# A change to a kernel

A Trainium2 kernel in raw Bass. Each change is traced through the code before it is run; then its result is given, and at the end why.

## The inputs

From the reference program:

~~~python
kernel_name = 'mk_adaln_d2_jaxref_r8_f3e6c4'
~~~

The reference program's inputs, by name, type and shape:

~~~text
L0_attn_x: float32 [1, 2048, 256]
L0_attn_Wq: float32 [256, 256]
L0_attn_Wk: float32 [256, 16]
L0_attn_Wv: float32 [256, 16]
L0_attn_Wo: float32 [256, 256]
L0_attn_bo: float32 [256]
L0_ffn_gate_weight: float32 [8, 256]
L0_ffn_wi: float32 [8, 256, 1024]
L0_ffn_wo: float32 [8, 1024, 256]
L0_c: float32 [1, 256]
L0_wmod: float32 [256, 1536]
L1_attn_W_in: float32 [256, 768]
L1_attn_b_in: float32 [768]
L1_attn_W_out: float32 [256, 256]
L1_attn_b_out: float32 [256]
L1_attn_gamma: float32 [256]
L1_attn_beta: float32 [256]
L1_ffn_gate_w: float32 [8, 256]
L1_ffn_w1: float32 [8, 512, 256]
L1_ffn_w2: float32 [8, 256, 512]
L1_ffn_w3: float32 [8, 512, 256]
L1_c: float32 [1, 256]
L1_wmod: float32 [256, 1536]
~~~

## The kernel

This version passes the check below. Parts that the changes do not touch are left out, as marked.

~~~python
import concourse.bass as bass
from concourse import mybir
from contextlib import ExitStack
FP = mybir.dt.float32
BF = mybir.dt.bfloat16
U32 = mybir.dt.uint32
ALU = mybir.AluOpType
ACT = mybir.ActivationFunctionType
AX = mybir.AxisListType
P = 128
T = 2048
D = 256
NT = T // P
KH = D // P
H, HD = 16, 16
GH = 4
NG = H // GH
QC = 512
NC = T // QC
TQ = QC // P
MODS = 6
SA, CA, GA, SB, CB, GB = range(MODS)
# ... lines 23 to 42 left out
    def step(ins):
        count[0] += 1
        ins.then_inc(sem, 1)
        eng.wait_ge(sem, count[0])
# ... lines 47 to 49 left out
def ln_stats(nc, dve, step, k, q, var_ready):
    tiles = range(TQ * q, TQ * (q + 1))
    for i in tiles:
        last = nc.vector.bn_stats(k.stats[:, i, :], k.x[:, i, :])
    step(last)
    for i in tiles:
        last = nc.vector.bn_aggr(k.mv[:, i, :], k.stats[:, i, :])
    step(last)
    nc.vector.tensor_scalar_add(k.var[:, TQ * q:TQ * (q + 1)], k.mv[:, TQ * q:TQ * (q + 1), 1],
                                EPS).then_inc(var_ready, 1)
def ln_tile_stats(nc, dve, step, k, i, var_ready):
    q = i // TQ
    last = nc.vector.bn_stats(k.stats[:, i, :], k.x[:, i, :])
    if i % TQ == TQ - 1:
# ... lines 64 to 67 left out
        nc.vector.tensor_scalar_add(k.var[:, TQ * q:TQ * (q + 1)], k.mv[:, TQ * q:TQ * (q + 1), 1],
                                    EPS).then_inc(var_ready, 1)
def ln_rstd(nc, pool, k, q, var_ready, rstd_ready):
    pool.wait_ge(var_ready, q + 1)
    s = slice(TQ * q, TQ * (q + 1))
    nc.gpsimd.tensor_tensor(k.rstd[:, s], k.var[:, s], k.mhalf[:, s], ALU.pow).then_inc(rstd_ready, 1)
def ln_apply(nc, dve, step, k, q, scale, shift, rstd_ready, h_ready):
    if rstd_ready is not None:
        dve.wait_ge(rstd_ready, q + 1)
    for i in range(TQ * q, TQ * (q + 1)):
        last = nc.vector.tensor_scalar(k.h[:, i, :], k.x[:, i, :], k.mv[:, i, 0:1], k.rstd[:, i:i + 1],
# ... lines 79 to 82 left out
    nc.vector.tensor_tensor(hq, hq, bcast(shift, TQ), ALU.add).then_inc(h_ready, 1)
def ln_bias(nc, dve, k, q, rstd_ready, bias_ready):
    if rstd_ready is not None:
        dve.wait_ge(rstd_ready, q + 1)
    s = slice(TQ * q, TQ * (q + 1))
    nc.vector.scalar_tensor_tensor(k.nbias[:, s], k.mv[:, s, 0], -1.0, k.rstd[:, s],
                                   ALU.mult, ALU.mult).then_inc(bias_ready, 1)
def ln_normal(nc, act, k, q, bias_ready, norm_ready):
    act.wait_ge(bias_ready, q + 1)
    for i in range(TQ * q, TQ * (q + 1)):
        last = nc.scalar.activation(k.h[:, i, :], k.x[:, i, :], ACT.Identity, bias=k.nbias[:, i:i + 1],
                                    scale=k.rstd[:, i:i + 1])
    last.then_inc(norm_ready, 1)
def ln_modulate(nc, dve, step, k, q, scale, shift, norm_ready, h_ready):
# ... lines 97 to 99 left out
    nc.vector.tensor_tensor(hq, hq, bcast(shift, TQ), ALU.add).then_inc(h_ready, 1)
def transpose_quarter(nc, k, src, q, banks):
    out = []
    for half in range(KH):
        for i in range(TQ):
            last = nc.tensor.transpose(banks[half][:, P * i:P * (i + 1)],
# ... lines 106 to 120 stand in the diff
    chunks, pairs = [], []
    for s, (c, g) in enumerate(groups):
        rows = [(hs, qt) for hs in range(GH) for qt in range(TQ * c, TQ * (c + 1))]
        for n, (hs, qt) in enumerate(rows):
            if c >= PAIRED and n % 2 == 0:
                pairs.append([(s,) + row for row in rows[n:n + 2]])
            for ck in range(c >= PAIRED, c + 1):
                chunks.append((s, hs, qt, ck, (len(pairs) - 1, n % 2) if c >= PAIRED and ck == 1 else None))
    start = [min(u for u, (t, kt) in enumerate(units) if t == s) for s in range(len(groups))]
    upto = [sum(ch[0] <= s for ch in chunks) for s in range(len(groups))]
    NU = len(units)
    due = [(-1, PRE)] + [(start[s] - 1 - MARGIN, upto[s]) for s in range(len(groups)) if upto[s] > PRE]
    due.append((NU - 1, len(chunks)))
    issued = [0] * NU
# ... lines 135 to 137 left out
    for u in range(NU - 2, -1, -1):
        issued[u] = max(issued[u], issued[u + 1] - 5)
    ready = [PRE] + issued
    order = (("A", 0), ("A", 1), ("B", 0), ("A", 2), ("B", 1), ("C", 0), ("A", 3), ("B", 2), ("C", 1), ("B", 3),
             ("C", 2), ("C", 3))
# ... lines 143 to 149 stand in the diff
    pre, n = [], 0
    for c in range(NC):
        for count in EARLY.get(c, ()):
# ... lines 153 to 165 stand in the diff
            first_use.setdefault(ch[4][0], min(u for u in range(NU) if issued[u] > n))
    per_unit, halves, k = [], [], 0
    for u in range(NU + 1):
        mine = [("P", n) for n in range(ready[u], ready[u + 1])] if u < NU else []
        first = len(entries)
        entries += mine + extras[u]
        copies = []
        while k < len(pairs) and first_use[k] <= u + 1:
            copies.append(k)
            k += 1
        if u < NU:
            halves += [("E", u, 0), ("E", u, 1)] + [("K", m) for m in copies]
        per_unit.append((list(range(first, first + len(mine))), list(range(first + len(mine), len(entries))), copies))
    assert k == len(pairs)
    return groups, units, chunks, pairs, halves, start, upto, entries, len(pre), per_unit
def phase_front(nc, k, a, sem, sb):
    groups, units, chunks, pairs, halves, start, upto, entries, NPRE, per_unit = front_schedule()
    at = {e: r for r, e in enumerate(entries)}
    place = {e: h for h, e in enumerate(halves)}
    last_of = {c: max(s for s, (cc, g) in enumerate(groups) if cc == c) for c in range(NC)}
    NU, NS = len(units), len(groups)
    diags = {u: n for n, u in enumerate(u for u, (s, kt) in enumerate(units) if kt >= TQ * groups[s][0])}
    last_unit = {start[s + 1] - 1 if s + 1 < NS else NU - 1: s for s in range(NS)}
    NROWDMA = 8
    ctx = ExitStack()
    with ctx:
        sc = [ctx.enter_context(nc.psum_tensor(f"f_s{s}", [P, 2, QC], FP)) for s in range(2)]
        ring = [ctx.enter_context(nc.psum_tensor(f"f_r{s}", [P, QC], FP)) for s in range(RING)]
        ot = ctx.enter_context(nc.psum_tensor("f_o", [P, QC], FP))
        pj = [sc[1][:, 0, :], sc[1][:, 1, :], ot[:, :]]
        wq, wo = sb("wq", [P, KH, D]), sb("wo", [P, KH, D])
        wqd = sb("wq_by_d", [P, KH, D])
        wk1, wk, wv = sb("wk1", [P, KH, HD]), sb("wk_rep", [P, KH, P]), sb("wv", [P, KH, HD])
        bo, kpart = sb("bo", [P, D]), sb("kpart", [P, 4])
# ... lines 200 to 206 stand in the diff
        ks, vaug = sb("ks", [P, T], BF), sb("vaug", [P, NT, 32])
        qs = sb("qs", [P, NC, H, QC], BF)
        minus = sb("minus", [P, 3, P], BF)
        prob = sb("prob", [P, 2, GH, QC])
# ... lines 211 to 219 stand in the diff
        onT = spare[:, 2 * D:4 * D].rearrange("p (s t n) -> p s t n", s=2, t=KH)
        ZW = E * CAP // P * DW // 2
        zeros = wmod[:, 1, :, :].rearrange("p t n -> p (t n)")[:, 0:ZW]
        marks = sb("marks", [P, 3, E * CAP // P], U32)
# ... lines 224 to 233 left out
        q_in = [sem(f"f_q_in{c}") for c in range(NC)]
        q_rest = sem("f_q_rest")
        ring_done, ring_used = sem("f_ring_done"), [sem(f"f_ring_used{b}") for b in range(RING)]
        gates_ready, wo_ready, bias_added = sem("f_gates_ready"), sem("f_wo_ready"), sem("f_bias_added")
        s_done, e_done, masked = sem("f_s_done"), sem("f_e_done"), sem("f_masked")
        pv_done, o_copied = sem("f_pv_done"), sem("f_o_copied")
        rows_ready, rows_in = sem("f_rows_ready"), [sem(f"f_rows_in{s}") for s in range(NS)]
        zero_set, zeroed, marks_set, marked = sem("f_zero_set"), sem("f_zeroed"), sem("f_marks_set"), sem("f_marked")
        var2_ready, rstd2_ready = sem("f_var2_ready"), sem("f_rstd2_ready")
        block = ctx.enter_context(nc.Block())
        def bank(r):
            return ring[r % RING]
        def uses(r):
            return r // RING + 1
        @block.tensor
        def _(pe):
            def free(r):
                if r >= RING:
                    pe.wait_ge(ring_used[r % RING], uses(r) - 1)
            def turn(c):
# ... lines 254 to 256 left out
                for half in range(KH):
                    for i in range(TQ):
                        last = nc.tensor.transpose(sc[0][:, half, P * i:P * (i + 1)],
                                                   xh[:, c % 2, i, P * half:P * (half + 1)], k.ident[:, :])
# ... lines 261 to 269 left out
            def take_away(c, step, j):
                pe.wait_ge(part_done, 9 * c + 3 * step + j + 1)
                piece = ks[:, QC * c:QC * (c + 1)] if j == 2 else parts[:, c % 2, step, j, :]
                nc.tensor.matmul(pj[j], minus[:, 1 + step if j == 2 else 0, :], piece, start=False, stop=True,
                                 skip_group_check=True).then_inc(pj_done, 1)
            def vals(r, c):
                free(r)
                pe.wait_ge(hT_ready, 2 * c + 2)
                for i in range(TQ):
                    for t in range(KH):
                        last = nc.tensor.matmul(bank(r)[:, HD * i:HD * (i + 1)], hT[:, c % 2, t, P * i:P * (i + 1)],
                                                wv[:, t, :], start=(t == 0), stop=(t == KH - 1))
# ... lines 282 to 292 stand in the diff
                c, g = groups[s]
                pe.wait_ge(part_done, 9 * (c + 1))
                pe.wait_ge(q_in[c], 16 * QLOADS)
                if c == 0 and g:
                    pe.wait_ge(q_rest, 16 * QLOADS)
            def maxima_product(dst, s, hs, qt, ck, w):
                c, g = groups[s]
                for j in range(4):
                    q0 = P * (qt % TQ) + 32 * j
                    last = nc.tensor.matmul(dst[32 * j:32 * (j + 1), :], qs[0:KROWS, c, GH * g + hs, q0:q0 + 32],
                                            ks[0:KROWS, QC * ck:QC * ck + w], start=True, stop=True,
# ... lines 304 to 308 left out
            def first_pass(r, n):
# ... lines 310 to 312 left out
                w = (qt % TQ + 1) * P if diag else QC
                free(r)
                if n == 0 or chunks[n - 1][0] != s:
                    queries(s)
# ... lines 317 to 325 stand in the diff
                ra = at[("A", i)]
                pe.wait_ge(ring_used[ra % RING], uses(ra))
                for t in range(KH):
                    last = nc.tensor.transpose(bank(r)[:, P * t:P * (t + 1)], on[:, i % 2, P * t:P * (t + 1)], k.ident[:, :])
                last.then_inc(ring_done, 1)
            def out_project(r, i):
                free(r)
                rb = at[("B", i)]
                pe.wait_ge(ring_used[rb % RING], uses(rb))
                pe.wait_ge(wo_ready, 2)
                for t in range(KH):
                    last = nc.tensor.matmul(bank(r)[:, 0:D], onT[:, i % 2, t, :], wo[:, t, :],
                                            start=(t == 0), stop=(t == KH - 1))
                last.then_inc(ring_done, 1)
            def entry(r):
                kind, n = entries[r]
                {"V": vals, "M": mod_rows, "P": first_pass, "A": out_turn, "B": norm_turn, "C": out_project}[kind](r, n)
            def scores(u, pair):
# ... lines 344 to 348 left out
                for i in range(2):
                    for j in range(4):
                        k0 = P * kt + 32 * j
                        last = nc.tensor.matmul(sc[h % 2][32 * j:32 * (j + 1), i, off:QC], ks[0:KALL, k0:k0 + 32],
                                                qs[0:KALL, c, GH * g + 2 * pair + i, off:QC],
                                                start=True, stop=True, tile_position=(0, 32 * j))
                last.then_inc(s_done, 1)
            def values(u):
# ... lines 357 to 363 left out
                if kt == 0 and s:
                    pe.wait_ge(o_copied, s)
                for j in range(GH):
                    last = nc.tensor.matmul(ot[32 * j:32 * (j + 1), off:QC], vaug[:, kt, :],
                                            prob[:, u % 2, j, off:QC], start=(kt == 0), stop=(kt == TQ * (c + 1) - 1),
# ... lines 369 to 372 left out
            for m in range(2):
                for half in range(KH):
                    for t in range(KH):
                        last = nc.tensor.matmul(ot[:, 2 * m + half:2 * m + half + 1],
                                                wmod[:, 0, t, D * m + P * half:D * m + P * (half + 1)],
# ... lines 378 to 404 left out
            for r in range(at[("V", NC - 1)] + 1, NPRE):
                entry(r)
            pe.wait_ge(part_done, 9 * NC)
            for u, (s, kt) in enumerate(units):
                mine, more, copies = per_unit[u]
# ... lines 410 to 421 left out
            values(NU - 1)
            for r in per_unit[NU][1]:
                entry(r)
        @block.scalar
        def _(act):
# ... lines 427 to 430 left out
            nc.scalar.activation(silu_c[:, :, :, :].rearrange("p l t n -> p (l t) n"),
                                 last_bcast(c_col[:, :, :].rearrange("p l t -> p (l t)"), P),
                                 ACT.Silu).then_inc(silu_done, 1)
            def copy_turned(c):
                if c >= 2:
                    act.wait_ge(ring_done, at[("V", c - 2)] + 1)
# ... lines 437 to 440 left out
            def piece(c, step, j):
                act.wait_ge(pj_done, 9 * c + 3 * step + j + 1)
                if j == 2:
                    nc.scalar.activation(ks[:, QC * c:QC * (c + 1)], pj[2], ACT.Identity, bias=kpart[:, 3:4],
                                         scale=kpart[:, 0:1]).then_inc(part_done, 1)
                else:
                    if c >= 2:
# ... lines 448 to 457 stand in the diff
                               bank(r)[:, 0:D]).then_inc(ring_used[r % RING], 1)
            def entry(r):
                kind, n = entries[r]
                if kind == "M":
                    copy_mod(r, n)
                if kind == "B":
                    copy_norm(r, n)
            def copy_out(s):
# ... lines 466 to 472 stand in the diff
                               wq[:, t, :].rearrange("p (h d) -> p d h", d=HD)).then_inc(wqd_ready, 1)
            act.wait_ge(col_ready, 2)
            act.wait_ge(const_in, 16 * 2)
            copy_turned(0)
            for c in range(NC):
                for j in range(3):
                    piece(c, 0, j)
                if c + 1 < NC:
                    copy_turned(c + 1)
                for step in range(1, 3):
                    for j in range(3):
                        piece(c, step, j)
            for r in range(NPRE):
                entry(r)
            for u, (s, kt) in enumerate(units):
# ... lines 488 to 491 left out
                for pair in range(2):
                    h = place[("E", u, pair)]
                    act.wait_ge(s_done, h + 1)
                    nc.scalar.activation(prob[:, u % 2, 2 * pair:2 * pair + 2, off:QC], sc[h % 2][:, :, off:QC],
# ... lines 496 to 498 left out
                for r in per_unit[u][0] + per_unit[u][1]:
                    entry(r)
            copy_out(NS - 1)
            for r in per_unit[NU][1]:
                entry(r)
        @block.vector
        def _(dve):
# ... lines 506 to 509 left out
            def normal(c):
# ... lines 511 to 513 left out
                for i in range(TQ):
                    n = TQ * c + i
                    last = nc.vector.tensor_scalar(xh[:, c % 2, i, :], k.x[:, n, :], k.mv[:, n, 0:1], k.rstd[:, n:n + 1],
                                                   ALU.subtract, ALU.mult)
                last.then_inc(xh_ready, 1)
            def copy_v(r, c):
# ... lines 520 to 537 stand in the diff
                t = qt % TQ
                w = (t + 1) * P if ck == c else QC
                dve.wait_ge(ring_done, r + 1)
                if ck == c:
                    nc.vector.tensor_tensor_reduce(unread[:, r % RING, 0:w], bank(r)[:, 0:w], causal[:, QC - w:QC], 1.0, NEG,
                                                   ALU.add, ALU.max, mpart[:, s % 2, hs, t, ck:ck + 1]).then_inc(ring_used[r % RING], 1)
                else:
                    nc.vector.reduce_max(mpart[:, s % 2, hs, t, ck:ck + 1], bank(r)[:, 0:w], AX.X).then_inc(ring_used[r % RING], 1)
                if n + 1 == upto[s]:
                    for m in range(max(0, r - RING + 1), r + 1):
                        dve.wait_ge(ring_used[m % RING], uses(m))
# ... lines 549 to 553 left out
            def normalise(r, i):
                dve.wait_ge(ring_done, r + 1)
                heads = bank(r)[:, :].rearrange("p (h d) -> p h d", d=32)
                step(nc.vector.reciprocal(inv[:, i % 2, :], heads[:, :, HD]))
                nc.vector.tensor_tensor(on[:, i % 2, :].rearrange("p (h d) -> p h d", d=HD), heads[:, :, 0:HD],
                                        last_bcast(inv[:, i % 2, :], HD), ALU.mult).then_inc(ring_used[r % RING], 1)
            def add_out(r, i):
                dve.wait_ge(ring_done, r + 1)
                dve.wait_ge(bias_added, i // TQ + 1)
                nc.vector.tensor_tensor(k.x[:, i, :], k.x[:, i, :], bank(r)[:, 0:D], ALU.add).then_inc(ring_used[r % RING], 1)
                dve.wait_ge(ring_used[r % RING], uses(r))
                ln_tile_stats(nc, dve, step, k, i, var2_ready)
            def entry(r):
                kind, n = entries[r]
# ... lines 568 to 571 left out
                if kind == "A":
                    normalise(r, n)
                if kind == "C":
# ... lines 575 to 582 left out
            nc.vector.tensor_copy(modcol[:, 0, :], ot[:, 0:KH]).then_inc(col_ready, 1)
            nc.vector.tensor_scalar_add(modcol[:, 1, :], ot[:, KH:2 * KH], 1.0).then_inc(col_ready, 1)
            normal(1)
            stats(2)
            stats(3)
            normal(2)
            normal(3)
            dve.wait_ge(causal_set, 2)
# ... lines 591 to 598 stand in the diff
                entry(r)
            dve.wait_ge(rstd2_ready, NC)
        @block.sync
        def _(sp):
            for layer, col in enumerate((a.L0_c, a.L1_c)):
                sp.dma_start(c_col[:, layer, :], col.rearrange("a (t p) -> p (a t)", p=P),
                             allow_slow_non_contiguous=True).then_inc(c_in, 16)
            wm = [w.rearrange("(t p) n -> p t n", p=P) for w in (a.L0_wmod, a.L1_wmod)]
            sp.dma_start(wmod[:, 0, :, 0:512], wm[0][:, :, 0:512]).then_inc(wmod_in[0], 16)
# ... lines 608 to 612 left out
            sp.dma_start(wmod[:, 0, :, 512:MODS * D], wm[0][:, :, 512:MODS * D]).then_inc(wmod_in[1], 16)
            sp.dma_start(wmod[:, 1, :, :], wm[1]).then_inc(wmod_in[2], 16)
# ... lines 615 to 619 left out
            def load_queries(c, h0, h1, landed):
                for part in range(3):
                    sp.wait_ge(spilled[part], 16 * (c + 1))
                src = k.q_dram[c, :, :, :].rearrange("s (d h) n -> (s d) (h n)", d=HD)[:, QC * h0:QC * h1]
                dst = qs[:, c, :, :].rearrange("r h n -> r (h n)")[:, QC * h0:QC * h1]
                for row, count in ((0, 3 * HD), (3 * HD, 3 * HD), (6 * HD, HD)):
                    sp.dma_start(dst[row:row + count, :], src[0:count, :]).then_inc(landed, 16)
# ... lines 627 to 632 left out
                            .rearrange("o h (t b r) -> o (h t) b r", b=4, r=32)[:, :, b, :]
                        sp.dma_start(dst, m2t[32 * b + NT * part:32 * b + NT * (part + 1), s, :]).then_inc(rows_in[s], 16)
            spill(0)
            load_queries(0, 0, GH, q_in[0])
# ... lines 637 to 645 stand in the diff
                    sp.wait_ge(zero_set, 1)
                    flat = k.disp[0:E * CAP, :].rearrange("(p r) d -> p (r d)", p=P)
                    for half in range(2):
                        sp.dma_start(flat[:, ZW * half:ZW * (half + 1)], zeros[:, :]).then_inc(zeroed, 16)
                if s == 6:
                    sp.wait_ge(zeroed, 16 * 2)
                    sp.wait_ge(marks_set, 3)
                    side = k.disp[0:E * CAP, D:DW].rearrange("(p r) (n two) -> p r n two", p=P, two=2)
                    with nc.allow_non_contiguous_dma(reason="7680 numbers, off the critical path"):
                        for n in range(3):
                            sp.dma_start(side[:, :, n, 0], marks[:, n, :].bitcast(FP)).then_inc(marked, 16)
            sp.wait_ge(marked, 16 * 3)
        @block.gpsimd
        def _(pool):
            step = stepper(pool, pool_step, [0])
            nc.gpsimd.memset(k.mhalf[:, :], -0.5).then_inc(half_set, 1)
            step(nc.gpsimd.memset(k.ident[:, :], 0.0))
            nc.gpsimd.affine_select(out=k.ident[:, :], in_=k.ident[:, :], compare_op=ALU.not_equal, fill=1.0,
                                    base=0, pattern=[[-1, P]], channel_multiplier=1).then_inc(ident_set, 1)
            pool.wait_ge(half_set, 1)
            ln_rstd(nc, pool, k, 0, var1_ready, rstd1_ready)
            pool.wait_ge(ident_set, 1)
            pool.wait_ge(const_in, 16 * 2)
            nc.gpsimd.tensor_scalar(minus[:, 0, :], k.ident[:, :], -1.0, None, ALU.mult).then_inc(minus_set, 1)
            for n in range(1, 3):
                nc.gpsimd.tensor_scalar(minus[:, n, :], k.ident[:, :], kpart[:, n:n + 1], None, ALU.mult).then_inc(minus_set, 1)
            for c in range(1, NC):
                ln_rstd(nc, pool, k, c, var1_ready, rstd1_ready)
# ... lines 674 to 676 left out
            nc.gpsimd.memset(causal[:, :], 0.0).then_inc(causal_set, 1)
            pool.wait_ge(causal_set, 1)
            nc.gpsimd.affine_select(out=causal[:, QC - P:QC], in_=causal[:, QC - P:QC], compare_op=ALU.is_ge, fill=NEG,
                                    base=0, pattern=[[-1, P]], channel_multiplier=1).then_inc(causal_set, 1)
# ... lines 681 to 693 stand in the diff
                pool.wait_ge(xh_ready, NC)
                for t in range(KH):
                    nc.gpsimd.tensor_tensor(wo[:, t, :], wo[:, t, :], k.mod[:, 0, GA, :], ALU.mult).then_inc(wo_ready, 1)
                nc.gpsimd.tensor_tensor(bo[:, :], bo[:, :], k.mod[:, 0, GA, :], ALU.mult).then_inc(done, 1)
# ... lines 698 to 718 stand in the diff
                        pool.wait_ge(e_done, place[("E", u, pair)] + 1)
# ... lines 720 to 727 stand in the diff
    sp.dma_start(k.wo_e[:, s, :, :], a.L0_ffn_wo[e, :, :].rearrange("(t p) n -> p t n", p=P)).then_inc(k.w_in0[s], 16)
MIX_LOADS = 8
def load_mix(sp, k, a):
# ... lines 731 to 740 left out
def phase_router(nc, k, a, sem, layer, gate_w):
    ctx = ExitStack()
    L = f"r{layer}_"
    with ctx:
        def sb(name, shape, dt=FP):
            return ctx.enter_context(nc.sbuf_tensor(L + name, shape, dt))
        rows = Named()
        rows.x, rows.mv, rows.rstd, rows.nbias, rows.h = k.x, k.mv, k.rstd, k.nbias, k.h
        if layer == 0:
# ... lines 750 to 754 left out
        tp = [[ctx.enter_context(nc.psum_tensor(f"{L}tp{s}{t}", [P, QC], FP)) for t in range(KH)] for s in range(2)]
# ... lines 756 to 759 left out
        hT = sb("hT", [P, 2, KH, QC]) if layer == 0 else k.hT1[:, :].rearrange("p (s t n) -> p s t n", s=2, t=KH)
        plT = ctx.enter_context(nc.psum_tensor(L + "plT", [P, QC], FP))
        lT = sb("lT", [P, 2, QC])
# ... lines 763 to 927 left out
        def _(act):
# ... lines 929 to 936 left out
            def copy_logit(q):
# ... lines 938 to 940 left out
                nc.scalar.copy(lT[0:E, q % 2, :], plT[0:E, :]).then_inc(lT_ready, 1)
            for q in range(NC):
                if q >= 2:
                    act.wait_ge(lT_done, q - 1)
                for half in range(KH):
                    act.wait_ge(tp_done, 2 * q + half + 1)
                    nc.scalar.copy(hT[:, q % 2, half, :], tp[q % 2][half][:, :]).then_inc(hT_ready, 1)
# ... lines 948 to 964 left out
        def _(dve):
# ... lines 966 to 975 left out
            dve.wait_ge(iota_ready, 3 if layer == 0 else 6)
# ... lines 977 to 1009 left out
            if layer == 0:
                step(ts(tmp[1][:, :, :], rank[:, :, :], float(CAP), None, ALU.is_lt))
                step(tt(tmp[1][:, :, :], tmp[1][:, :, :], one_hot[0][:, :, :], ALU.mult))
                kept = small[0]
# ... lines 1014 to 1023 left out
            else:
# ... lines 1025 to 1045 left out
                dve.sem_inc(inv_ready, 1)
# ... lines 1047 to 1120 left out
def phase_experts0(nc, k, a, sem):
# ... lines 1122 to 1124 left out
    with ctx:
# ... lines 1126 to 1143 left out
        o_copied = sem("p5_o_copied")
# ... lines 1145 to 1170 left out
        def _(pe):
# ... lines 1172 to 1181 left out
            def expert(i, s, more):
# ... lines 1183 to 1194 left out
                for r, (r0, rn) in enumerate(RT):
                    b = (3 * s + r) % 2
                    pe.wait_ge(o_copied, e * 3 + r + 1)
# ... lines 1198 to 1215 left out
        def _(act):
            act.sem_inc(gelu_done, 2)
            with act.Fori(0, E // 2) as i:
                for s in range(2):
# ... lines 1220 to 1222 left out
                    nc.scalar.copy(rowsT[:, s, 1, :], pt[1][:, :]).then_inc(rowsT_ready, 1)
# ... lines 1224 to 1227 left out
        def _(dve):
            dve.sem_inc(o_copied, 2)
            def pair(i, first):
                for s in range(2):
# ... lines 1232 to 1234 left out
                    for r, (r0, rn) in enumerate(RT):
                        dve.wait_ge(o_done, e * 3 + r + 1)
                        if rn == P:
                            nc.vector.scalar_tensor_tensor(outr[:, s, r, :], po[(3 * s + r) % 2][:, :],
                                                           rows[:, s, r, D + 1:D + 2], k.mod[:, 0, GB, :],
                                                           ALU.mult, ALU.mult).then_inc(o_copied, 1)
                        else:
                            nc.vector.scalar_tensor_tensor(outr[:, s, r, 0:P], po[(3 * s + r) % 2][:, 0:P],
                                                           side[:, s, 1:2], gb2[:, :],
                                                           ALU.mult, ALU.mult).then_inc(o_copied, 1)
            for t in range(KH):
                rn = RT[2][1]
                nc.vector.tensor_copy(gb2[rn * t:rn * (t + 1), :],
                                      k.mod[rn * t:rn * (t + 1), 0, GB, P * t:P * (t + 1)]).then_inc(gb_ready, 1)
# ... lines 1249 to 1253 left out
        def _(pool):
            for e in range(E):
                s = e % 2
                for r, (r0, rn) in enumerate(RT):
                    pool.wait_ge(o_copied, e * 3 + r + 1 + 2)
                    if rn == P:
                        nc.gpsimd.indirect_dma_start(
                            out=k.sum0, out_offset=bass.IndirectOffsetOnAxis(ap=rows[:, s, r, D:D + 1].bitcast(U32), axis=0),
                            in_=outr[:, s, r, :], in_offset=None, compute_op=ALU.add).then_inc(stored[s], 16)
                    else:
                        nc.gpsimd.indirect_dma_start(
                            out=halves, out_offset=bass.IndirectOffsetOnAxis(ap=side[:, s, 0:1].bitcast(U32), axis=0),
                            in_=outr[:, s, r, 0:P], in_offset=None, compute_op=ALU.add).then_inc(stored[s], 16)
            for s in range(2):
                pool.wait_ge(stored[s], 16 * STORES * (E // 2))
def phase_mix(nc, k, a, sem):
    ctx = ExitStack()
    with ctx:
        def sb(name, shape, dt=FP):
            return ctx.enter_context(nc.sbuf_tensor("m_" + name, shape, dt))
        def ps(name, shape):
            return ctx.enter_context(nc.psum_tensor("m_" + name, shape, FP))
# ... lines 1276 to 1299 left out
        A = sb("A", [P, KH])
# ... lines 1301 to 1303 left out
        rstd2 = sb("rstd2", [P, NT])
# ... lines 1305 to 1307 left out
        inner.var, inner.rstd, inner.mhalf, inner.nbias = var2, rstd2, k.mhalf, nbias2
        x_in = [sem(f"m_x_in{q}") for q in range(NC)]
        var_ready, rstd_ready = sem("m_var_ready"), sem("m_rstd_ready")
        var2_ready, rstd2_ready = sem("m_var2_ready"), sem("m_rstd2_ready")
# ... lines 1312 to 1335 left out
        def _(pool):
# ... lines 1337 to 1349 left out
            def token_weights(q):
                pool.wait_ge(norm_ready, 2 * TQ * (q + 1))
                s = slice(TQ * q, TQ * (q + 1))
                nc.gpsimd.tensor_tensor(inv_n[:, s, :].rearrange("p i s -> p (i s)"),
                                        norm2[:, s, :].rearrange("p i s -> p (i s)"),
                                        k.mhalf[:, 0:2 * TQ], ALU.pow).then_inc(inv_ready, 1)
                pool.wait_ge(inv_ready, q + 1)
                nc.gpsimd.tensor_tensor(w_tok[:, s, 0], inv_n[:, s, 0], inv_n[:, s, 1], ALU.mult).then_inc(w_ready, 1)
            def add_gated(q):
# ... lines 1359 to 1362 left out
                nc.gpsimd.tensor_tensor(quarter(k.x, q), quarter(k.x, q), quarter(k.h, q), ALU.add).then_inc(hb_ready, 1)
# ... lines 1364 to 1385 left out
        def _(dve):
# ... lines 1387 to 1420 left out
            gate = k.mod[:, 1, GA, :]
# ... lines 1422 to 1445 left out
            for i in range(TQ, NT):
                products(i)
                if i == 2 * TQ - 1:
                    tt(w_out[:, :, :], w_out[:, :, :], bcast(gate, KH), ALU.mult).then_inc(wout_ready, 1)
                    tt(b_out[:, :], b_out[:, :], gate, ALU.mult).then_inc(wout_ready, 1)
# ... lines 1451 to 1464 left out
            nc.vector.tensor_scalar(A[:, :], pAt[:, :], 0.25, 0.5, ALU.mult, ALU.add).then_inc(A_ready, 1)
            dve.wait_ge(A_ready, 1)
            dve.wait_ge(wout_ready, 3)
            nc.vector.tensor_scalar(w_sc[:, 0, :], w_out[:, 0, :], A[:, 0:1], None, ALU.mult).then_inc(wsc_ready, 1)
# ... lines 1469 to 1471 left out
            tt(b_all[:, :], pbc, b_out[:, :], ALU.add).then_inc(wc_ready, 1)
            dve.wait_ge(wc_ready, 2)
            for i in range(NT):
                if i % TQ == 0:
                    q = i // TQ
                    dve.wait_ge(hb_ready, q + 1)
                    tt(quarter(k.x, q), quarter(k.x, q), bcast(b_all[:, :], TQ), ALU.add).then_inc(sum_ready, 1)
                    dve.wait_ge(sum_ready, q + 1)
                dve.wait_ge(y_done, i + 1)
                tt(k.x[:, i, :], k.x[:, i, :], pk[i % 2][:, :], ALU.add).then_inc(y_used, 1)
# ... lines 1482 to 1488 left out
        def _(act):
# ... lines 1490 to 1511 left out
            nc.scalar.copy(wqT[:, :, :].rearrange("p t n -> p (t n)"), pwc[:, :]).then_inc(wqT_ready, 1)
# ... lines 1513 to 1530 left out
            nc.scalar.activation(w_sc[:, 1, :], w_out[:, 1, :], ACT.Copy, scale=A[:, 1:2]).then_inc(wsc_ready, 1)
# ... lines 1532 to 1601 left out
def phase_experts1(nc, k, a, sem, out):
    FT = F1 // P
    ctx = ExitStack()
    with ctx:
# ... lines 1606 to 1608 left out
        py = [ctx.enter_context(nc.psum_tensor(f"e1_y{s}", [P, D], FP)) for s in range(2)]
# ... lines 1610 to 1697 left out
        def _(act):
            def rows(i, s):
                b = 2 * i + s
                act.wait_ge(t_done, b + 1)
                nc.scalar.copy(xT[:, s, :, :], px[:, :, :]).then_inc(xT_ready, 1)
# ... lines 1703 to 1708 left out
            def gate_weights(i, s):
                e = act.value_load(k.block_expert[0:1, bass.ds(2 * i + s, 1)], min_val=0, max_val=E - 1)
                nc.scalar.copy(wg[:, s, :], k.w1T[:, e, 0, :]).then_inc(wg_ready, 1)
# ... lines 1712 to 1729 left out
        def _(dve):
            def gate(b):
# ... lines 1732 to 1752 left out
            nc.vector.tensor_tensor(w_part[:, :], w_part[:, :], pw[:, 1, :], ALU.add).then_inc(w_step, 1)
            dve.wait_ge(w_step, 2)
            nc.vector.tensor_tensor(w_row[:, :], w_part[:, :], pw[:, 0, :], ALU.add).then_inc(w_step, 1)
# ... lines 1756 to 1774 left out
        def _(pool):
# ... lines 1776 to 1781 left out
            def scatter(b, s):
# ... lines 1783 to 1785 left out
                nc.gpsimd.indirect_dma_start(
                    out=k.sum1, out_offset=bass.IndirectOffsetOnAxis(ap=k.row_of[:, b:b + 1], axis=0),
                    in_=y[:, s, :], in_offset=None, compute_op=ALU.add).then_inc(stored[s], 16)
# ... lines 1789 to 1823 left out
def build(nc, a, out, upto=99):
    ctx = ExitStack()
    with ctx:
        def sem(name):
            return ctx.enter_context(nc.semaphore(name))
        early = []
        def early_sem(name):
            early.append(nc.alloc_semaphore(name=name))
            return early[-1]
        def sbuf(stack, name, shape, dt=FP):
            return stack.enter_context(nc.sbuf_tensor("k_" + name, shape, dt))
# ... lines 1835 to 1846 left out
        k.mod = sbuf(ctx, "mod", [P, 2, MODS, D])
        k.mv = sbuf(ctx, "mv", [P, NT, 2])
        k.var = sbuf(ctx, "var", [P, NT])
        k.rstd = sbuf(ctx, "rstd", [P, NT])
        k.mhalf = sbuf(ctx, "mhalf", [P, NT])
        k.weight = sbuf(ctx, "weight", [P, 2, NT])
        k.block_expert = sbuf(ctx, "block_expert", [P, NB], U32)
        k.ident = sbuf(ctx, "ident", [P, P])
        k.ident_bf = sbuf(ctx, "ident_bf", [P, P], BF)
        k.maskq = sbuf(ctx, "maskq", [P, P], BF)
        k.before = sbuf(ctx, "before", [P, P], BF)
# ... lines 1858 to 1932 left out
~~~

## The check

Each version is built for the chip and then run in the instruction-level simulator with its race detector on. The run must end, and the outputs must be finite and agree with the reference within bounds. A version can fail by a data race, a semaphore race, a deadlock, NaN or inf, wrong values, a read of memory that it has not written, or a refusal by the build. The simulator fills memory that was never written with NaN and refuses most reads of bytes that still belong to an earlier tile.

## Change 1, to the kernel above

~~~diff
--- before.py
+++ after.py
@@ -106,15 +106,16 @@
                                        src[:, TQ * q + i, P * half:P * (half + 1)], k.ident[:, :])
         out.append(last)
     return out
-PRE = 44
-EARLY = {2: (2, 2, 2, 1, 1, 1, 1, 1, 1), 3: (3, 3, 3, 2, 2, 2, 2, 2, 2)}
+PRE = 45
+EARLY = {2: (2,) * 9, 3: (3,) * 9}
 MARGIN = 4
+GATE_AT = 8
+MOD_ORDER = [GA, SA, CA, SB, CB, GB] + list(range(MODS, 2 * MODS))
 RING = 3
 QLOADS = 3
 COPIES = 3
 PAIRED = NC
-ORDER = ([(c, 0) for c in range(NC)] + [(NC - 1, g) for g in range(1, NG)]
-         + [(c, g) for c in range(NC - 2, -1, -1) for g in range(1, NG)])
+ORDER = [(c, g) for c in range(NC) for g in range(NG)]
 def front_schedule():
     groups = list(ORDER)
     units = [(s, kt) for s, (c, g) in enumerate(groups) for kt in range(TQ * (c + 1))]
@@ -143,7 +144,7 @@
     extras = {u: [] for u in range(NU + 1)}
     for s, (c, g) in enumerate(groups):
         if (c, g) == [t for t in groups if t[0] == c][-1]:
-            first = min(start[s] + TQ * (c + 1) + 2, NU - len(order) + 1) if c else NU
+            first = (start[4] + 2, start[8] + 2, start[15] - 4, NU)[c]
             for n, (kind, t) in enumerate(order):
                 extras[min(first + n, NU)].append((kind, TQ * c + t))
     entries = []
@@ -153,13 +154,10 @@
             pre += [("P", n + j) for j in range(count)]
             n += count
         pre.append(("V", c))
-    for m in range(PRE - n):
-        pre.append(("P", n + m))
-        if m % 2 == 0 and m // 2 < 6:
-            pre.append(("M", m // 2))
-    assert ("M", 5) in pre
-    for e in pre:
-        entries.append(e)
+    assert n == PRE
+    entries += pre
+    for n, m in enumerate(MOD_ORDER):
+        extras[1 + n].append(("M", m))
     first_use = {}
     for n, ch in enumerate(chunks):
         if ch[4]:
@@ -200,7 +198,7 @@
         c_col, silu_c = sb("c_col", [P, 2, KH]), sb("silu_c", [P, 2, KH, P])
         wmod = sb("wmod", [P, 2, KH, MODS * D])
         modcol = sb("modcol", [P, 2, KH])
-        gate_mag, gate_sgn = sb("gate_mag", [P, 2, D]), sb("gate_sgn", [P, 2, D])
+        gate_mag, gate_sgn = sb("gate_mag", [P, D]), sb("gate_sgn", [P, D])
         xh = k.h[:, 0:2 * TQ, :].rearrange("p (s i) d -> p s i d", s=2)
         hT = k.h[:, 2 * TQ:4 * TQ, :].rearrange("p i d -> p (i d)").rearrange("p (s t n) -> p s t n", s=2, t=KH)
         parts = sb("q_parts", [P, 2, 3, KH, QC], BF)
@@ -211,9 +209,7 @@
         mpart = sb("mpart", [P, 2, GH, TQ, NC])
         mneg, m2, m2t = sb("mneg", [P, GH, TQ]), sb("m2", [P, 2, GH, TQ], BF), sb("m2t", [P, NS, 32], BF)
         causal, unread = sb("causal", [P, QC]), sb("unread", [P, RING, QC], BF)
-        kept = k.h[:, :, :].rearrange("p i d -> p (i d)").rearrange("p (s g n) -> p s g n", s=2, g=NG)
-        own = sb("oT", [P, 2, NG, QC])
-        oT = [own[:, 0], own[:, 1], kept[:, 0], kept[:, 1]]
+        oT = sb("oT", [P, 2, NG, QC])
         spare = wmod[:, 0, :, :].rearrange("p t n -> p (t n)")
         inv = sb("inv_sum", [P, 2, H])
         on = spare[:, 0:2 * D].rearrange("p (s d) -> p s d", s=2)
@@ -282,11 +278,10 @@
                 last.then_inc(ring_done, 1)
             def mod_rows(r, n):
                 free(r)
-                layer, piece = divmod(n, 3)
+                layer, m = divmod(n, MODS)
                 pe.wait_ge(wmod_in[1 + layer], 16)
                 for t in range(KH):
-                    last = nc.tensor.matmul(bank(r)[:, :], silu_c[:, layer, t, :],
-                                            wmod[:, layer, t, 512 * piece:512 * (piece + 1)],
+                    last = nc.tensor.matmul(bank(r)[:, 0:D], silu_c[:, layer, t, :], wmod[:, layer, t, D * m:D * (m + 1)],
                                             start=(t == 0), stop=(t == KH - 1))
                 last.then_inc(ring_done, 1)
             def queries(s):
@@ -317,9 +312,9 @@
                 maxima_product(bank(r)[:, 0:w], s, hs, qt, ck, w).then_inc(ring_done, 1)
             def out_turn(r, i):
                 free(r)
-                pe.wait_ge(o_copied, last_of[i // TQ] + 1)
+                pe.wait_ge(o_copied, NG * (i // TQ) + NG)
                 for g in range(NG):
-                    last = nc.tensor.transpose(bank(r)[:, P * g:P * (g + 1)], oT[i // TQ][:, g, P * (i % TQ):P * (i % TQ + 1)], k.ident[:, :])
+                    last = nc.tensor.transpose(bank(r)[:, P * g:P * (g + 1)], oT[:, i // TQ % 2, g, P * (i % TQ):P * (i % TQ + 1)], k.ident[:, :])
                 last.then_inc(ring_done, 1)
             def norm_turn(r, i):
                 free(r)
@@ -448,10 +443,9 @@
                         act.wait_ge(spilled[step], 16 * (c - 1))
                     nc.scalar.copy(parts[:, c % 2, step, j, :], pj[j]).then_inc(part_done, 1)
             def copy_mod(r, n):
-                layer, third = divmod(n, 3)
+                layer, m = divmod(n, MODS)
                 act.wait_ge(ring_done, r + 1)
-                nc.scalar.copy(k.mod[:, layer, :, :].rearrange("p m d -> p (m d)")[:, 512 * third:512 * (third + 1)],
-                               bank(r)[:, :]).then_inc(ring_used[r % RING], 1)
+                nc.scalar.copy(k.mod[:, layer, m, :], bank(r)[:, 0:D]).then_inc(ring_used[r % RING], 1)
             def copy_norm(r, i):
                 act.wait_ge(ring_done, r + 1)
                 nc.scalar.copy(onT[:, i % 2, :, :].rearrange("p t n -> p (t n)"),
@@ -466,7 +460,9 @@
                 c, g = groups[s]
                 u = max(v for v in last_unit if last_unit[v] == s)
                 act.wait_ge(pv_done, u + 1)
-                nc.scalar.copy(oT[c][:, g, :], ot[:, :]).then_inc(o_copied, 1)
+                if c >= 2 and g == 0:
+                    act.wait_ge(ring_done, at[("A", TQ * (c - 2) + TQ - 1)] + 1)
+                nc.scalar.copy(oT[:, c % 2, g, :], ot[:, :]).then_inc(o_copied, 1)
             act.wait_ge(wq_in, 16 * 3)
             for t in range(KH):
                 nc.scalar.copy(wqd[:, t, :].rearrange("p (d h) -> p d h", d=HD),
@@ -520,18 +516,19 @@
                 dve.wait_ge(ring_done, r + 1)
                 nc.vector.tensor_copy(vaug[:, TQ * c:TQ * (c + 1), 0:HD],
                                       bank(r)[:, 0:TQ * HD].rearrange("p (i d) -> p i d", d=HD)).then_inc(ring_used[r % RING], 1)
-            def gates(layer):
-                for n in range(3):
-                    r = at[("M", 3 * layer + n)]
-                    dve.wait_ge(ring_used[r % RING], uses(r))
-                m = k.mod[:, layer, :, :].rearrange("p (b m) d -> p b m d", b=2)
-                step(nc.vector.tensor_scalar_add(m[:, :, 1, :], m[:, :, 1, :], 1.0))
-                gate = m[:, :, 2, :]
-                step(nc.vector.tensor_scalar(gate_sgn[:, :, :], gate, 0.0, 2.0, ALU.is_ge, ALU.mult))
-                step(nc.vector.scalar_tensor_tensor(gate_mag[:, :, :], gate, -1.0, gate, ALU.mult, ALU.max))
-                step(nc.vector.tensor_scalar_max(gate_mag[:, :, :], gate_mag[:, :, :], 0.25))
-                step(nc.vector.scalar_tensor_tensor(gate, gate_sgn[:, :, :], -1.0, gate_mag[:, :, :], ALU.add, ALU.mult))
-                dve.sem_inc(gates_ready, 1)
+            def have(layer, m):
+                r = at[("M", MODS * layer + m)]
+                dve.wait_ge(ring_used[r % RING], uses(r))
+            def gate_row(layer, m):
+                have(layer, m)
+                gate = k.mod[:, layer, m, :]
+                step(nc.vector.tensor_scalar(gate_sgn[:, :], gate, 0.0, 2.0, ALU.is_ge, ALU.mult))
+                step(nc.vector.scalar_tensor_tensor(gate_mag[:, :], gate, -1.0, gate, ALU.mult, ALU.max))
+                step(nc.vector.tensor_scalar_max(gate_mag[:, :], gate_mag[:, :], 0.25))
+                step(nc.vector.scalar_tensor_tensor(gate, gate_sgn[:, :], -1.0, gate_mag[:, :], ALU.add, ALU.mult))
+            def scale_row(layer, m):
+                have(layer, m)
+                step(nc.vector.tensor_scalar_add(k.mod[:, layer, m, :], k.mod[:, layer, m, :], 1.0))
             def maxima(r, n):
                 s, hs, qt, ck, mate = chunks[n]
                 c, g = groups[s]
@@ -591,8 +588,17 @@
             for r in range(NPRE):
                 entry(r)
             for u in range(NU):
-                if u in (2, 4):
-                    gates(u // 2 - 1)
+                if u == GATE_AT:
+                    gate_row(0, GA)
+                    dve.sem_inc(gates_ready, 1)
+                if u == NU - 6:
+                    scale_row(0, CB)
+                    gate_row(0, GB)
+                if u == NU - 4:
+                    for m in (CA, CB):
+                        scale_row(1, m)
+                    for m in (GA, GB):
+                        gate_row(1, m)
                 for r in per_unit[u][0] + per_unit[u][1]:
                     entry(r)
             for r in per_unit[NU][1]:
@@ -637,9 +643,9 @@
             load_queries(0, GH, H, q_rest)
             for c in range(1, NC):
                 spill(c)
+                load_queries(c, 0, H, q_in[c])
                 if c >= 2:
                     rows(c - 2)
-                load_queries(c, 0, H, q_in[c])
             for s in range(2, NS):
                 rows(s)
                 if s == 2:
@@ -681,13 +687,14 @@
             pool.wait_ge(pool_step, 3)
             nc.gpsimd.affine_select(out=k.before[:, :], in_=k.ones_bf[:, :], compare_op=ALU.is_gt, fill=0.0,
                                     base=0, pattern=[[1, P]], channel_multiplier=-1)
-            pool.wait_ge(ring_done, at[("M", 5)] + 1)
-            nc.gpsimd.memset(zeros[:, :], 0.0).then_inc(zero_set, 1)
             per = E * CAP // P
             for n, (base, each) in enumerate(((T, 1), (2 * T, 2), (2 * T + 1, 2))):
                 nc.gpsimd.iota(marks[:, n, :], pattern=[[each, per]], base=base,
                                channel_multiplier=each * per).then_inc(marks_set, 1)
             done = sem("f_bias_step")
+            def clear():
+                pool.wait_ge(ring_done, at[("M", MOD_ORDER[-1])] + 1)
+                nc.gpsimd.memset(zeros[:, :], 0.0).then_inc(zero_set, 1)
             def fold_gate():
                 pool.wait_ge(gates_ready, 1)
                 pool.wait_ge(wo_in, 16)
@@ -698,21 +705,18 @@
                 pool.wait_ge(done, 1)
             def add_bias(c):
                 nc.gpsimd.tensor_tensor(quarter(k.x, c), quarter(k.x, c), bcast(bo[:, :], TQ), ALU.add).then_inc(bias_added, 1)
-            done_order = sorted(range(NC), key=lambda c: at[("C", TQ * c + TQ - 1)])
-            unit_of = {r: v for v in range(NU) for r in per_unit[v][1]}
-            rstd_after = {unit_of[at[("C", TQ * c + TQ - 1)]] + 1: n for n, c in enumerate(done_order) if at[("C", TQ * c + TQ - 1)] in unit_of}
-            def rstd2(n):
-                c = done_order[n]
-                pool.wait_ge(var2_ready, n + 1)
-                s_ = slice(TQ * c, TQ * (c + 1))
-                nc.gpsimd.tensor_tensor(k.rstd[:, s_], k.var[:, s_], k.mhalf[:, s_], ALU.pow).then_inc(rstd2_ready, 1)
+            rstd_after = {u: n for n, u in enumerate([max(v for v in range(NU) if ("C", TQ * c + TQ - 1) in
+                                                          [entries[r] for r in per_unit[v][1]]) + 1 for c in range(NC - 1)])
+                          for u in [u]}
             for u, (s, kt) in enumerate(units):
-                if u == 12:
+                if u == 16:
                     fold_gate()
-                if u in range(13, 17):
-                    add_bias(u - 13)
+                if u in (17, 18, 19, 24):
+                    add_bias((17, 18, 19, 24).index(u))
+                if u == 26:
+                    clear()
                 if u in rstd_after:
-                    rstd2(rstd_after[u])
+                    ln_rstd(nc, pool, k, rstd_after[u], var2_ready, rstd2_ready)
                 if u in diags:
                     off = (kt - TQ * groups[s][0]) * P
                     for pair in range(2):
@@ -720,8 +724,7 @@
                         block_ = prob[:, u % 2, 2 * pair:2 * pair + 2, off:off + P]
                         nc.gpsimd.affine_select(out=block_, in_=block_, compare_op=ALU.is_ge, fill=0.0, base=0,
                                                 pattern=[[0, 2], [1, P]], channel_multiplier=-1).then_inc(masked, 1)
-            for n in range(len(rstd_after), NC):
-                rstd2(n)
+            ln_rstd(nc, pool, k, NC - 1, var2_ready, rstd2_ready)
             pool.wait_ge(rstd2_ready, NC)
 def load_weights0(sp, k, a, e, s):
     sp.dma_start(k.wi[:, s, :, :], a.L0_ffn_wi[e, :, :].rearrange("(t p) n -> p t n", p=P)).then_inc(k.w_in0[s], 16)
~~~

### Trace

1. The diff, hunk by hunk.
 - Constants: `PRE` 45, `EARLY` 18 + 27, `GATE_AT`, `MOD_ORDER`, and `ORDER` now sorted by c, then g.
 - `front_schedule`: the start of the output chain per c; the M entries leave the prologue for `extras[1 + n]`.
 - Buffers: `gate_mag`, `gate_sgn` become [P, D]; `oT` becomes [P, 2, NG, QC] and no longer aliases `k.h`.
 - PE: `mod_rows` makes one row of D per ring entry; `out_turn` waits on `o_copied` at `NG * (i // TQ) + NG`.
 - ACT: `copy_mod` per row; `copy_out` waits before reusing an `oT` slot.
 - DVE: `gates` is split into `gate_row` and `scale_row`, at u = 8, NU - 6 and NU - 4.
 - SP: `load_queries` now precedes `rows(c - 2)`.
 - Pool: the memset of `zeros` moves into `clear()`, called at u == 26; fold, bias and rstd points move.

2. Unit numbers. c = 0 has 4 groups of 4 units, 0 to 15; c = 1 has 4 of 8, 16 to 47; c = 2 has 4 of 12, 48 to 95; c = 3 has 4 of 16, 96 to 159. NU = 160, `start[4]` = 16, `start[8]` = 48, `start[15]` = 144. Groups 0 to 3 are (0,0), (0,1), (0,2), (0,3); group 4 is (1,0).

3. Does the prologue count hold? `(2,) * 9` gives 18 and `(3,) * 9` gives 27, so n = 45 and `assert n == PRE` holds. V3 is the last prologue entry, so `range(at[("V", NC - 1)] + 1, NPRE)` is empty. Chunks 0 to 44 all lie in groups 0 to 2, all with c = 0. `queries(1)` waits `q_rest`, whose load SP issues right after the first `q_in[0]` load. That is satisfied before c = 2 begins.

4. Can the swap in SP block? At c = 2, `rows(0)` needs chunk 15, and c = 2 holds chunks 0 to 17. At c = 3, `rows(1)` needs chunk 31, and c = 3 runs to chunk 44. The loads write query rows 0 to 111 (48 + 48 + 16). ACT's `act.wait_ge(spilled[step], 16 * (c - 1))` at c = 3 asks only for spills 0 and 1. No cycle here.

5. M entries. `MOD_ORDER` has 12 items, so entry n sits at unit 1 + n, units 1 to 12. GA of layer 0 is at unit 1, before DVE's `u == GATE_AT`. Layer 0's last row is at unit 6. `on` and `onT` alias `wmod[:, 0]` and are first written from the A and B entries at unit 18 on, behind those products in ring order. `bank(r)[:, 0:D]` is 256 fp32 columns, half a bank. Is CA of layer 0 left without its +1? The front takes it from `modcol`, through `tensor_scalar_add(modcol[:, 1, :], ..., 1.0)`, so within the printed lines that row is not needed again.

6. `oT` reuse. Slot c % 2 is rewritten for c = 2 from group 8; `copy_out` waits for `ring_done` of ("A", 3). That A entry sits at unit 24 (order index 6 after first = 18), long before. For c = 3, group 12 waits ("A", 7), at unit 56, before unit 96. Both close.

7. The move of `zeros`. The increment of `zero_set` formerly came from a memset ahead of Pool's unit loop. It now comes only from `clear()`: `nc.gpsimd.memset(zeros[:, :], 0.0).then_inc(zero_set, 1)`, called under `if u == 26`. Who waits on it? SP: `for s in range(2, NS):` `rows(s)` `if s == 2:` followed by `sp.wait_ge(zero_set, 1)`. These SP lines did not move with it. Does SP owe anything to units before 26 when it stops there?

8. What SP has done at that point: `rows(0)`, `rows(1)` and `rows(2)`. `rows(3)` is the next trip of the same loop, after the wait. It is the printed place where `m2t[..., s, :]` is sent to `qs` with `.then_inc(rows_in[s], 16)`. Group 3 is (0,3), units 12 to 15. Under the old order, too, group 3 followed the wait, but the memset did not depend on any unit, so the wait ended.

9. What Pool needs to reach u = 26. `diags` takes every unit with `kt >= TQ * groups[s][0]`; for c = 0 that is kt >= 0, so all of units 0 to 15. At unit 12 Pool executes `pool.wait_ge(e_done, place[("E", u, pair)] + 1)`. There are no pair copies, since `PAIRED = NC`, so `halves` holds only E entries and place(12, 0) = 24; the wait is for 25.

10. What raises `e_done` to 25: ACT's exponential of unit 12, behind `act.wait_ge(s_done, h + 1)`, which needs PE's `scores(12, 0)`. Those products read `qs[0:KALL, c, GH * g + 2 * pair + i, off:QC]`, including the maxima rows that `rows(3)` supplies. The wait itself lies in the left-out lines 410 to 421. However, `rows_in` is a semaphore per group and these products are its reader; the passing version cannot read those rows unordered. Were there no wait, the same access would be unordered against the DMA instead. The Trainium skill's page on DMA engines states that the completion semaphore is the ordering a kernel author has for DMA data.

11. Closing the circle: SP waits `zero_set` → Pool at u = 26 → Pool at u = 12 waits `e_done` 25 → ACT waits `s_done` 25 → PE waits `rows_in[3]` → SP's `rows(3)`, behind the `zero_set` wait. Could SP pass by another increment? The printed lines give `zero_set` only one. Could Pool skip unit 12? Its loop is static and in order. Pool's `fold_gate` at u = 16 and `add_bias` at 17 to 19 also stand after unit 12 and change nothing.

12. Remaining places. `clear` waits for the last M at unit 12, so the memset would not overtake a read of `wmod[:, 1]`. `rstd_after` takes units 30, 62 and 152, where c = 0, 1, 2 finish C at 29, 61 and 151. `out_turn` counts: c = 3 asks for 16, and `copy_out(NS - 1)` supplies the sixteenth before the entries of unit NU. The gate scratch shrinks, so space falls. No refusal appears.

13. Weighing. The arithmetic of the schedule, the ring and the `oT` reuse closes. The circle through `zero_set` does not depend on timing and is met at unit 12, in the front phase, before any output exists. The one unseen wait in it is PE's on `rows_in[3]`, which the passing code's correctness requires. The forecast is a hang: SP, Pool, ACT and PE wait on each other for ever.

Verdict before the run: it deadlocks (chance of passing: 4 in 100).

### Result

The version deadlocked.

~~~text
DeadlockException: Deadlock detected!
simulate(): machine quiescent with 29 timeline(s) still parked — deadlock:
  core 0 I-10313: parked on SemWait { wait: SyncWait { sync_type: semaphore, id: 166, ant_name: Some("f_zero_set"), wait_mode: sem_ge_imm, wait_value: Some(1), wait_reg: None }, receive_overhead_ns: 0 }
  core 0 I-1050: parked on SemWait { wait: SyncWait { sync_type: semaphore, id: 153, ant_name: Some("f_rows_in3"), wait_mode: sem_ge_imm, wait_value: Some(128), wait_reg: None }, receive_overhead_ns: 12 }
  core 0 I-10523: parked on SemWait { wait: SyncWait { sync_type: semaphore, id: 145, ant_name: Some("f_e_done"), wait_mode: sem_ge_imm, wait_value: Some(25), wait_reg: None }, receive_overhead_ns: 35 }
[cut]
~~~

## Trying a fix

Steps 7 to 11 found this circle. Before its cut, the message shows all three links: `f_zero_set` at 1, `f_rows_in3` at 128, `f_e_done` at 25. SP must supply every row set that Pool needs before unit 26, so its wait moves behind `rows(5)`; `clear()` keeps its place.

~~~diff
--- before.py
+++ after.py
@@ -649,5 +649,5 @@
             for s in range(2, NS):
                 rows(s)
-                if s == 2:
+                if s == 5:
                     sp.wait_ge(zero_set, 1)
                     flat = k.disp[0:E * CAP, :].rearrange("(p r) d -> p (r d)", p=P)
~~~

Pool reaches unit 26 after the diagonals of units 0 to 15 and 20 to 23, in groups 0 to 4. Rows for those groups and for group 5, units 24 to 31, are now sent before SP waits. Chunks for `rows(5)` are due by unit 19. The marks at `s == 6` still follow the zeros. No buffer or count changes. A later fault that the early hang hid is the main risk; the printed waits for `oT` and the gates close. Chance of passing: 87 in 100.

The patched version passed the check.

The run confirms that the circle is gone and no second fault was behind it; the patched version was not run on a chip. The patch cures the fault, since SP sends every row set that Pool needs for `clear()` first. "Shows all three links" is false: step 11 also has ACT's `s_done` wait, which the message does not print. The row sets after `rows(5)` still stand behind `zero_set`. By the printed code, `s == 4` should also do (not run).

## Why change 1 failed

The deciding rule is from the code: every wait's increment lies behind another of the waits. In the first kernel the same SP wait was safe because the memset stood before Pool's unit loop, and its own wait was on `ring_done` for `("M", 5)`, then a prologue entry, so it needed no unit. The Trainium skill's architecture page says engines synchronize only through semaphores, so a chip would likely hang too (not run).

The trace in hindsight. Steps 7 to 11 decided it and hold.

Step 10 rested on left-out lines for the wait on `rows_in[3]`; the message settles that a wait on it exists and is parked. Step 8 gave `qs` as the row target, whose base name is not printed; the cycle needs only `rows_in[s]`.

Steps 3 to 6 and 12 closed the other risks; the patched version leaves the lines they treat as they were and passes, which agrees. The trace named no second fault, and the run showed none.

To carry over. When an increment moves from a prologue into a late trip of an in-order loop, find every wait on it and check whether the waiting engine still owes something that an earlier trip of that loop needs.
